# A change to a kernel

A Trainium2 kernel in raw Bass. Each change is traced through the code before it is run; then its result is given, and at the end why.

## The kernel

This version passes the check below. Parts that the changes do not touch are left out, as marked.

~~~python
from contextlib import ExitStack
import numpy as np
import concourse.bass as bass
from concourse import mybir
fp32 = mybir.dt.float32
fp32r = mybir.dt.float32r
ALU = mybir.AluOpType
ACT = mybir.ActivationFunctionType
AX = mybir.AxisListType.X
BATCH, SEQ, DIM = 64, 64, 256
ROWS = BATCH * SEQ
PART = 128
TILES = ROWS // PART
# ... lines 14 to 33 left out
MOE_TILES = {"moe0": (16, 16), "moe1": (20, 12)}
def moe_blocks(tiles, experts, top):
    return (tiles * PART * top - experts) // PART + experts
class Ticks:
    def __init__(self):
        self.n = 0
    def one(self):
        self.n += 1
        return 1
class Router:
    def __init__(self, nc, st, name, stage, h, c, EXPERTS, TOP, norm, GRP, slot=None, wk=None, expert=None, rows=None):
        sb = lambda n, s, d=fp32: st.enter_context(nc.sbuf_tensor(f"{name}_r_{n}", s, d))
        sem = lambda n: nc.alloc_semaphore(f"{name}_r_{n}")
        n = MOE_TILES[stage][h]
        self.n, self.h, self.c, self.stage, self.EXPERTS, self.TOP, self.norm, self.GRP = n, h, c, stage, EXPERTS, TOP, norm, GRP
# ... lines 49 to 69 left out
        self.wk = sb("wk", [PART, n, TOP])[:] if wk is None else wk
# ... lines 71 to 79 left out
        self.idx_ready, self.wk_ready, self.expert_ready = sem("idx"), sem("wk"), sem("expert")
# ... lines 81 to 100 left out
    def spread(self, dve, g, row):
        stats, mv, var = self.stats, self.mv, self.var
        for t in range(self.GRP):
            dve.bn_stats(stats[:, t, :], row(self.GRP * g + t)).then_inc(self.stat, self.stat_ticks.one())
        dve.wait_ge(self.stat, self.stat_ticks.n)
        for t in range(self.GRP):
            dve.bn_aggr(mv[:, t, :], stats[:, t, :]).then_inc(self.stat, self.stat_ticks.one())
# ... lines 108 to 111 left out
        else:
            dve.tensor_tensor(var[:], mv[:, :, 0], mv[:, :, 0], ALU.mult).then_inc(self.stat, self.stat_ticks.one())
            dve.wait_ge(self.stat, self.stat_ticks.n)
            dve.tensor_tensor(var[:], var[:], mv[:, :, 1], ALU.add).then_inc(self.stat, self.stat_ticks.one())
# ... lines 116 to 121 left out
    def centre(self, dve, g):
        dve.wait_ge(self.rstd_ready, g + 1)
        past(dve, self.row_ready, self.GRP * g)
        dve.scalar_tensor_tensor(out=self.shift[:], in0=self.mv[:, :, 0], scalar=-1.0, in1=self.rstd[:],
                                 op0=ALU.mult, op1=ALU.mult).then_inc(self.shift_ready, 1)
# ... lines 127 to 165 left out
    def choose(self, dve, first, tiles, graded):
        s = slice(first, first + tiles)
        E, route, ticks, top8, TOP = self.EXPERTS, self.route, self.ticks, self.top8, self.TOP
        dve.wait_ge(self.score_out, graded)
        for t in range(first, first + tiles):
            dve.max(top8[:, t, :], self.score[:, t, 0:E]).then_inc(route, ticks.one())
        dve.wait_ge(route, ticks.n)
        dve.memset(top8[:, s, TOP:8], LOWEST).then_inc(route, ticks.one())
# ... lines 174 to 176 left out
        for t in range(first, first + tiles):
            dve.match_replace(self.left[:, t, :], top8[:, t, :], self.score[:, t, :], MARK).then_inc(route, ticks.one())
        dve.wait_ge(route, ticks.n)
        dve.tensor_tensor(self.picked[:, s, :], self.left[:, s, 0:E], self.score[:, s, 0:E], ALU.not_equal
                          ).then_inc(route, ticks.one())
    def tally(self, dve):
        dve.wait_ge(self.route, self.ticks.n)
        dve.tensor_reduce(self.count[:], self.picked[:].rearrange("p t e -> p e t"), AX, ALU.add).then_inc(self.count_ready, 1)
# ... lines 185 to 197 left out
    def place(self, dve):
# ... lines 199 to 201 left out
        dve.tensor_tensor(above, self.kept[:, 0:E].unsqueeze(2).to_broadcast([PART, E, n]),
                          self.thr[:, 0:n].unsqueeze(1).to_broadcast([PART, E, n]), ALU.is_gt).then_inc(route, ticks.one())
        dve.wait_ge(route, ticks.n)
        dve.tensor_reduce(self.blocks_of[:], above, AX, ALU.add).then_inc(route, ticks.one())
        dve.wait_ge(route, ticks.n)
        dve.tensor_copy(run[0][:, pad:], self.blocks_of[:]).then_inc(route, ticks.one())
        now, d = 0, 1
        while d < E:
            dve.wait_ge(route, ticks.n)
            dve.tensor_tensor(run[1 - now][:, pad:], run[now][:, pad:], run[now][:, pad - d:pad + E - d], ALU.add
                              ).then_inc(route, ticks.one())
            now, d = 1 - now, 2 * d
        self.sums = run[now]
        dve.wait_ge(route, ticks.n)
        dve.tensor_tensor(self.base[:], run[now][:, pad:], self.blocks_of[:], ALU.subtract).then_inc(route, ticks.one())
        dve.tensor_scalar(self.ended[:], run[now][:, pad:], self.order[:], None, ALU.is_le).then_inc(route, ticks.one())
        dve.wait_ge(route, ticks.n)
        dve.tensor_scalar(self.base[:], self.base[:], float(PART), 1.0, ALU.mult, ALU.add).then_inc(route, ticks.one())
        dve.tensor_reduce(self.passed[:], self.ended[:], AX, ALU.add).then_inc(self.passed_ready, 1)
        dve.wait_ge(route, ticks.n)
        dve.tensor_tensor(self.key[:], self.kept[:, E:].rearrange("p (t e) -> p t e", e=E),
                          self.base[:].unsqueeze(1).to_broadcast([PART, n, E]), ALU.add).then_inc(route, ticks.one())
        dve.wait_ge(route, ticks.n)
        dve.tensor_tensor(self.key[:], self.key[:], self.picked[:], ALU.mult).then_inc(route, ticks.one())
        dve.wait_ge(route, ticks.n)
        for t in range(n):
            dve.max(self.top8[:, t, :], self.key[:, t, :]).then_inc(route, ticks.one())
        dve.wait_ge(route, ticks.n)
        dve.tensor_scalar_add(self.slot, self.top8[:, :, 0:self.TOP], -1.0).then_inc(self.idx_ready, 1)
    def limits(self, dve, out, more, done):
        E = self.EXPERTS
        dve.wait_ge(self.route, self.ticks.n)
        dve.tensor_scalar_add(out, self.sums[0:1, self.pad + E - self.TOP:self.pad + E], float(more)).then_inc(done, 1)
# ... lines 235 to 243 left out
    def weigh(self, dve):
        E, n, route, ticks, weight, wsum = self.EXPERTS, self.n, self.route, self.ticks, self.weight, self.wsum
        dve.wait_ge(self.exp_ready, 1)
        dve.tensor_tensor(weight[:], weight[:], self.picked[:], ALU.mult).then_inc(route, ticks.one())
        dve.wait_ge(route, ticks.n)
        dve.tensor_reduce(wsum[:], weight[:], AX, ALU.add).then_inc(route, ticks.one())
        dve.wait_ge(route, ticks.n)
        dve.reciprocal(wsum[:], wsum[:]).then_inc(route, ticks.one())
        dve.wait_ge(route, ticks.n)
        dve.tensor_tensor(weight[:], weight[:], wsum[:].unsqueeze(2).to_broadcast([PART, n, E]), ALU.mult
                          ).then_inc(route, ticks.one())
        dve.wait_ge(route, ticks.n)
        same = self.left[:, :, 0:E]
        for k in range(self.TOP):
            dve.tensor_tensor(same, self.key[:], self.top8[:, :, k:k + 1].to_broadcast([PART, n, E]), ALU.is_equal
                              ).then_inc(route, ticks.one())
            dve.wait_ge(route, ticks.n)
            dve.tensor_tensor(same, same, weight[:], ALU.mult).then_inc(route, ticks.one())
            dve.wait_ge(route, ticks.n)
            dve.tensor_reduce(self.wk[:, :, k], same, AX, ALU.add).then_inc(self.wk_ready, 1)
# ... lines 264 to 267 left out
        to = self.c["moe_rows"][self.h]
# ... lines 269 to 284 left out
    def leave(self, sp):
# ... lines 286 to 288 left out
        sp.dma_start(self.out[1], self.wk).then_inc(self.saved, 16)
# ... lines 290 to 296 left out
def stage_softmax_attention(nc, x_in, x_out, ctx, c):
    HEADS, GROUPS, KC, T, HALF, PAIRS = 16, 4, 8, 256, 2, 8
    SPLIT = 3 * KC
    LOAD, RING, KEEP = 4, 16, 4
# ... lines 301 to 303 left out
    sem = lambda n: nc.alloc_semaphore("soft_" + n)
    with st:
# ... lines 306 to 310 left out
        gate, shift = sb("gate", [PART, 1]), sb("shift", [PART, 1])
# ... lines 312 to 326 left out
        packed, sums = sb("packed", [PART, 2, T]), sb("sums", [PART, 2, T])
        rsum, on = sb("rsum", [PART, T]), sb("on", [PART, 2, T])
# ... lines 329 to 340 left out
        const_in, zeroed, gate_ready, shift_ready = sem("const_in"), sem("zeroed"), sem("gate"), sem("shift")
        ident_ready, rep_init, bias_mm = sem("ident"), sem("rep_init"), sem("bias_mm")
        x_in_s, c_in_s = ([sem(f"{n}{i}") for i in range(RING // LOAD)] for n in ("x", "c"))
# ... lines 344 to 354 left out
        stored = [sem(f"stored{i}") for i in range(KEEP)]
# ... lines 356 to 365 left out
        with nc.Block() as block:
            @block.sync
            def _(sp):
# ... lines 369 to 382 left out
                for i in every:
# ... lines 384 to 396 left out
                    if live(i - 3):
                        sp.wait_ge(xo_ready, i - 2)
                        sp.dma_start(x_out[i - 3], xo[:, (i - 3) % KEEP, :]).then_inc(stored[(i - 3) % KEEP], 16)
# ... lines 400 to 409 left out
                for s in range(KEEP):
                    sp.wait_ge(stored[s], 16 * TILES // KEEP)
# ... lines 412 to 415 left out
            def _(pool):
# ... lines 417 to 426 left out
                for i in every:
# ... lines 428 to 451 left out
                    if live(n):
# ... lines 453 to 456 left out
                        pool.tensor_tensor(roped[:], by_cos[:], by_sin[:], ALU.add).then_inc(roped_ready, 1)
# ... lines 458 to 460 left out
                    if live(t):
                        pool.wait_ge(rsum_ready, t + 1)
                        past(pool, wo_ready, t - 1)
                        pool.tensor_tensor(on[:, t % 2, :], packed[:, t % 2, :], rsum[:], ALU.mult).then_inc(on_ready, 1)
# ... lines 465 to 470 left out
            def _(act):
                act.wait_ge(const_in, 16 * NCONST)
                act.wait_ge(zeroed, 6)
                act.activation(gate[:], cols[:, 6:7], ACT.Tanh).then_inc(gate_ready, 1)
# ... lines 475 to 488 left out
                for i in every:
# ... lines 490 to 501 left out
                    if live(n):
                        act.wait_ge(low_ready, n + 1)
                        past(act, qkrot_ready, n - 1)
                        act.activation(xn[:, n % 2, :], xt[:, n % RING, :], ACT.Identity, bias=low[:], scale=rstd[:]
# ... lines 506 to 536 left out
                    if live(t):
# ... lines 538 to 541 left out
                        act.activation(y[:, t % 2, :], p_x[1][:, 0:T], ACT.Identity, bias=shift[:], scale=gate[:]
                                       ).then_inc(y_ready, 1)
            @block.vector
            def _(dve):
# ... lines 546 to 551 left out
                dve.tensor_scalar(shift[:], p_x[0][:, 7:8], cols[:, 4:5], gate[:], ALU.add, ALU.mult
                                  ).then_inc(shift_ready, 1)
                def rope(n, rotated):
# ... lines 555 to 559 left out
                    for s in range(2):
                        b = 2 * s + int(rotated)
                        dve.scalar_tensor_tensor(out=out[:, s * T:(s + 1) * T], in0=p_x[1][:, s * T:(s + 1) * T],
                                                 scalar=cols[:, b:b + 1], in1=table[:, s * T:(s + 1) * T],
                                                 op0=ALU.add, op1=ALU.mult).then_inc(done, 1)
# ... lines 565 to 576 left out
                for i in every:
                    new = i + 5
                    maxima(i, 0)
                    if live(new):
                        dve.wait_ge(x_in_s[new // LOAD % 4], 16 * (new // RING + 1))
                        dve.bn_stats(stats[:], xt[:, new % RING, :]).then_inc(stats_ready, 1)
# ... lines 583 to 596 left out
                    if live(new):
                        dve.wait_ge(rstd_ready, new + 1)
                        dve.scalar_tensor_tensor(out=low[:], in0=mv[:, 0:1], scalar=-1.0, in1=rstd[:],
                                                 op0=ALU.mult, op1=ALU.mult).then_inc(low_ready, 1)
# ... lines 601 to 614 left out
                    if live(t):
                        dve.wait_ge(pack_in[t % 2], PACK * (t // 2 + 1))
                        past(dve, on_ready, t)
                        dve.reciprocal(rsum[:], sums[:, t % 2, :]).then_inc(rsum_ready, 1)
            @block.tensor
            def _(pe):
# ... lines 621 to 663 left out
                def project(n, rotated):
# ... lines 665 to 669 left out
                    else:
                        pe.wait_ge(xn_ready, n + 1)
                        pe.wait_ge(c_in_s[n // LOAD % 4], 16 * (n // RING + 1))
# ... lines 673 to 675 left out
                    pe.matmul(p_x[1][:, T:2 * T], w_in[:, 2 + r, :], ct[:, n % RING, :], start=True, stop=True
                              ).then_inc(qkrot_ready if rotated else qk_ready, 1)
                for i in every:
# ... lines 679 to 690 left out
                    past(pe, vaug_ready, min(v, TILES))
                    past(pe, peak_ready, min(n, TILES))
# ... lines 693 to 704 left out
                    if live(v):
                        for sc in range(HALF):
                            mm = pe.matmul(p_x[0][:, sc * PART:(sc + 1) * PART],
                                           ct[:, v % RING, sc * PART:(sc + 1) * PART], w_in[:, 4, :], start=True, stop=True)
# ... lines 709 to 714 left out
                    if live(t):
                        pe.wait_ge(on_ready, t + 1)
                        past(pe, sin_done, 2 * min(i + 5, TILES))
# ... lines 718 to 720 left out
                    if routed(i - 5) or i in (RANK, RANK + 1):
                        past(pe, vaug_ready, min(i + 4, TILES))
                        past(pe, peak_ready, min(i + 2, TILES))
# ... lines 724 to 767 left out
def experts(nc, name, x_in, x_out, w_gate, w_up, w_down, c, EXPERTS, HIDDEN, TOP, norm, skip=None, then=None):
    KC = DIM // PART
    MC = HIDDEN // PART
    COUNT = MOE_TILES[name]
    EVERY = 2
    SUMS = 3 * KC // MC
    STORE_LAG, LOAD_LAG = 4, 5
    PARTS = len(COUNT)
    FIRST = [sum(COUNT[:h]) for h in range(PARTS)]
    tiles_of = lambda h: range(FIRST[h], FIRST[h] + COUNT[h])
    NEW = COUNT[1]
    GRP = 4
    GROUPS = NEW // GRP
    BLOCKS = [moe_blocks(n, EXPERTS, TOP) for n in COUNT]
    START = [sum(BLOCKS[:h]) for h in range(PARTS)]
    ALL = sum(BLOCKS)
# ... lines 784 to 787 left out
    HELD = 3 if then is None else 12
    AHEAD = MC == 1
    st = ExitStack()
    sem = lambda n: nc.alloc_semaphore(f"{name}_{n}")
    xs_rows = c["moe_rows"]
    ys_rows = [nc.dram_tensor(f"{name}_ys_rows", (SLOTS[0], DIM), fp32, kind="Internal").ap(), c["moe_ys"][0:SLOTS[1], :]]
    with st:
        def sb(n, s, d=fp32, of=st):
            return of.enter_context(nc.sbuf_tensor(f"{name}_{n}", s, d))
        own = st
        if then is not None:
            own = ExitStack()
            with ExitStack() as early:
                sb("first", [PART, LinearEarly.WEND], of=early)
                yg, xd = sb("yg", [PART, HELD, TOP, DIM], of=early), sb("xd", [PART, SUMS, DIM], of=early)
            ahead = then(nc, st)
        wk, slot_id = sb("wk", [PART, TILES, TOP]), sb("slot_id", [PART, TILES, TOP], U32)
        w_hi, w_lo = (sb(n, [PART, EXPERTS, KC, W2], fp32r, own) for n in ("w_hi", "w_lo"))
        if then is None:
# ... lines 807 to 810 left out
            yg, xd = sb("yg", [PART, HELD, TOP, DIM]), sb("xd", [PART, SUMS, DIM])
            filled = max(RAWS * KC * W2, (NEW + GRP) * DIM) - (HELD * TOP + SUMS) * DIM
# ... lines 813 to 817 left out
        if then is not None:
# ... lines 819 to 823 left out
        sk = sb("sk", [PART, SUMS, DIM]) if norm == "rms" else None
        ident = sb("ident", [PART, PART], of=own)
        g_col, gate = sb("g_col", [PART, 1], of=own), sb("gate", [PART, 1], of=own)
        expert_of, until = sb("expert_of", [1, ALL], U32, own), sb("until", [1, TOP], U32, own)
        spare = sb("spare", [1, 4], of=own)
        new = slice(FIRST[1], TILES)
        route = Router(nc, own, name, name, 1, c, EXPERTS, TOP, norm, GRP, slot_id[:, new, :], wk[:, new, :], expert_of[:, START[1]:], x_new)
        bank = lambda n: own.enter_context(nc.psum_tensor(f"{name}_{n}", [PART, CHUNK], fp32))
        p_t, p_gu, p_at, p_y = ([bank(f"{n}{i}") for i in range(2)] for n in ("pt", "pgu", "pat", "py"))
        const_in, gate_ready, table_in = sem("const_in"), sem("gate"), sem("table")
        x_in_s = [sem(f"x{g}") for g in range(GROUPS)]
        raw_in = [sem(f"raw{i}") for i in range(RAWS)]
        whi_ready, wlo_ready, gated, until_ready = sem("whi"), sem("wlo"), sem("gated"), sem("until")
        down_in = [sem(f"down{e}") for e in range(EXPERTS)]
        xs_in = [sem(f"xs{i}") for i in range(3)]
        xt_mm, xhi_ready, xlo_ready = sem("xt_mm"), sem("xhi"), sem("xlo")
        gu_mm, silu_ready, act_ready = sem("gu_mm"), sem("silu"), sem("act")
# ... lines 841 to 852 stand in the diff
        RANK = CHOOSE + 3 * GROUPS
        PLACE, MAP, WEIGH = RANK + 1, RANK + 3, RANK + 5
        if then is not None:
            own.close()
            linear = LinearAttention(ahead, st)
        LATE = FIRST[1]
        def written(eng, blocks):
            for i in range(3):
                eng.wait_ge(ys_out[i], 16 * ((blocks - i + 2) // 3))
        def combined_behind(b):
            t, rest = divmod(b - START[1] - 6, EVERY)
            return t if rest == 0 and 0 <= t < COUNT[0] and b < ALL else None
        with nc.Block() as block:
            @block.sync
            def _(sp):
# ... lines 868 to 877 left out
                    if b == START[1]:
                        sp.wait_ge(route.sent, 16 * NEW * TOP)
                    past(sp, xt_mm, b - 2)
                    sp.dma_start(xs[:, b % 3, :], xs_rows[h][n * PART:(n + 1) * PART]).then_inc(xs_in[b % 3], 16)
                def load_sum(t):
                    past(sp, stored[t % SUMS], 16 * (t // SUMS))
                    sp.dma_start(xd[:, t % SUMS, :], x_in[t]).then_inc(xd_in[t % SUMS], 16)
                    if norm == "rms":
# ... lines 886 to 892 stand in the diff
                            sp.wait_ge(stored[i], 16 * ((t - i) // SUMS + 1))
                def prepare(b):
                    if b in range(2, 2 + 2 * ahead.PIECES, 2):
                        ahead.load_weights(sp, b // 2 - 1)
                    if b == 12:
                        ahead.load_consts(sp)
                    for n in range(2):
                        if b == 13 + 2 * n:
# ... lines 901 to 904 left out
                def load_new(g):
                    at_ = FIRST[1] + GRP * g
                    sp.dma_start(x_new[:, GRP * g:GRP * (g + 1), :], x_in[at_:at_ + GRP].rearrange("t p d -> p t d")
                                 ).then_inc(x_in_s[g], 16)
                for b in range(-3, ALL):
                    if b + 3 < EXPERTS:
                        load_w(b + 3)
                    if b + 3 < ALL:
                        load_rows(b + 3)
                    if b + 3 < EXPERTS:
                        load_down(b + 3)
                    if AHEAD and b + 3 < GROUPS:
                        load_new(b + 3)
                    if not AHEAD and b + 3 == EXPERTS:
                        sp.wait_ge(wlo_ready, EXPERTS)
                        for g in range(GROUPS):
                            load_new(g)
                    if b == START[1]:
# ... lines 923 to 929 stand in the diff
                        store_sum(t)
                    if then is not None:
                        prepare(b - START[1])
                behind = [t for t in (combined_behind(b) for b in range(ALL)) if t is not None]
# ... lines 934 to 950 stand in the diff
            @block.gpsimd
            def _(pool):
                route.clear(pool)
                for g in range(GROUPS):
                    route.root(pool, g)
                if then is not None:
                    ahead.clear(pool)
                def gather(t, k):
                    apart = then is None and t >= FIRST[1]
                    if not apart:
                        past(pool, final, t - HELD + 1)
                    h = int(t >= FIRST[1])
                    pool.indirect_dma_start(
                        out=taken(t, k), out_offset=None, in_=ys_rows[h],
                        in_offset=bass.IndirectOffsetOnAxis(ap=slot_id[:, t, k:k + 1], axis=0),
                        bounds_check=SLOTS[h] - 1, oob_is_err=False
                    ).then_inc(late_in[t - FIRST[1]] if apart else yg_in[t % HELD], 16)
                route.send(pool, 0, NEW * TOP, (y_ready, PLACE, START[1] - PLACE - 4))
                pool.wait_ge(table_in, 48)
                pool.wait_ge(route.sent, 16 * NEW * TOP)
                written(pool, START[1])
                for t in tiles_of(0):
                    for k in range(TOP):
                        if AHEAD:
                            pool.wait_ge(y_ready, START[1] + TOP * t + k)
                        gather(t, k)
                if then is not None:
                    ahead.root(pool, 0)
                    written(pool, ALL)
                    for t in tiles_of(1):
# ... lines 981 to 988 left out
                for k in reversed(range(TOP)):
                    stored_to = pool.value_load(until[0:1, TOP - 1 - k:TOP - k], min_val=START[1] + 4, max_val=ALL + 3)
                    pool.wait_ge(y_ready, stored_to)
                    pool.tensor_tensor(spare[0:1, 0:1], route.half_neg[0:1, 0:1], route.half_neg[0:1, 0:1], ALU.add).then_inc(reached, 1)
                    pool.wait_ge(reached, TOP - k)
                    for t in tiles_of(1):
                        gather(t, k)
            @block.scalar
            def _(act):
# ... lines 998 to 1000 left out
                for dst, src in zip((slot_id[:, 0:COUNT[0], :], wk[:, 0:COUNT[0], :], expert_of[:, 0:BLOCKS[0]]), c[name + "_tables"]):
# ... lines 1002 to 1004 left out
                act.activation(gate[:], g_col[:], ACT.Tanh).then_inc(gate_ready, 1)
# ... lines 1006 to 1029 left out
                for b in range(-2, ALL + 2):
                    if b + 2 < EXPERTS:
                        high(b + 2)
                    if b + 2 < ALL:
# ... lines 1034 to 1037 left out
                    if 0 <= b + 1 < ALL:
# ... lines 1039 to 1042 left out
                    if 0 <= b < ALL:
# ... lines 1044 to 1054 left out
                    if then is not None and b - START[1] in range(16, 16 + 2 * ahead.PIECES, 2):
                        ahead.high(act, (b - START[1] - 16) // 2)
                if then is not None:
                    linear.scalar(act, lambda: written(act, ALL))
            @block.vector
            def _(dve):
                sums = Ticks()
                def low(e):
                    for k in range(KC):
                        dve.wait_ge(whi_ready, KC * e + k + 1)
                        if norm == "layer":
                            op = dve.tensor_tensor(w_lo[:, e, k, :], raw[:, e % RAWS, k, :], w_hi[:, e, k, :].bitcast(fp32), ALU.subtract)
                        else:
                            op = dve.scalar_tensor_tensor(out=w_lo[:, e, k, :], in0=raw[:, e % RAWS, k, :], scalar=route.norm_w[:, k:k + 1],
                                                          in1=w_hi[:, e, k, :].bitcast(fp32), op0=ALU.mult, op1=ALU.subtract)
                    op.then_inc(wlo_ready, 1)
                route.prepare(dve)
                def routing(b):
# ... lines 1073 to 1084 left out
                        route.place(dve)
                        route.limits(dve, until[:], START[1] + 3, until_ready)
                    if b == WEIGH:
                        route.weigh(dve)
                        if norm == "layer":
                            dve.wait_ge(route.wk_ready, TOP)
                            dve.tensor_scalar(wk[:], wk[:], gate[:], None, ALU.mult).then_inc(gated, 1)
                            dve.wait_ge(gated, 1)
                def combine(t):
                    dve.wait_ge(xd_in[t % SUMS], (32 if norm == "rms" else 16) * (t // SUMS + 1))
                    if then is None and t >= FIRST[1]:
                        dve.wait_ge(late_in[t - FIRST[1]], 16 * TOP)
                    else:
                        dve.wait_ge(yg_in[t % HELD], 16 * TOP * (t // HELD + 1))
                    row = xd[:, t % SUMS, :]
                    for k in range(TOP):
                        past(dve, added, sums.n if k else 0)
                        op = dve.scalar_tensor_tensor(out=row, in0=taken(t, k), scalar=wk[:, t, k:k + 1], in1=row,
                                                      op0=ALU.mult, op1=ALU.add)
                        if norm == "layer" and k == TOP - 1:
                            op.then_inc(final, 1)
                        else:
                            op.then_inc(added, sums.one())
                    if norm == "rms":
                        dve.wait_ge(added, sums.n)
                        dve.scalar_tensor_tensor(out=row, in0=row, scalar=gate[:], in1=sk[:, t % SUMS, :],
                                                 op0=ALU.mult, op1=ALU.add).then_inc(final, 1)
                dve.wait_ge(table_in, 48)
                dve.wait_ge(gate_ready, 1)
                for b in range(-2, ALL + 1):
                    if b + 2 < EXPERTS:
                        low(b + 2)
                    if b + 2 < ALL:
# ... lines 1118 to 1121 left out
                    if 0 <= b + 1 < ALL:
                        dve.wait_ge(silu_ready, b + 2)
                        past(dve, at_mm, b)
                        dve.tensor_tensor(act_f[:, (b + 1) % 2, :], silu[:, (b + 1) % 2, :],
                                          p_gu[(b + 1) % 2][:, HIDDEN:W2], ALU.mult).then_inc(act_ready, 1)
# ... lines 1127 to 1132 left out
                    t = combined_behind(b)
                    if t is not None:
                        combine(t)
                    if then is not None and b - START[1] in range(17, 17 + 2 * ahead.PIECES, 2):
                        ahead.low(dve, (b - START[1] - 17) // 2)
                    if then is not None and b == ALL - 8:
                        ahead.statistics(dve, 0)
                    if then is not None and b == ALL - 2:
                        ahead.normalise(dve, 0)
                if then is not None:
                    linear.vector(dve, lambda n: combine(LATE + n) if LATE + n < TILES else None)
                    return
# ... lines 1145 to 1152 stand in the diff
                pe.wait_ge(table_in, 48)
                def routing(b):
                    bank = p_y[b % 2]
                    for i in range(2):
                        g = behind(b, TURN + i)
                        if g is not None:
                            past(pe, y_ready, b - 1)
                            route.turn(pe, GRP * g + 2 * i, 2, bank, ident[:])
# ... lines 1161 to 1189 left out
                def up(b, e):
# ... lines 1191 to 1195 left out
                    for k in range(KC):
                        hi, lo = (w[:, bass.ds(e, 1), k, :].rearrange("p a h -> p (a h)") for w in (w_hi, w_lo))
# ... lines 1198 to 1220 left out
                for b in range(-2, ALL + 1):
                    if b + 2 < ALL:
                        turn_rows(b + 2)
                    if 0 <= b + 1 < ALL:
# ... lines 1225 to 1230 left out
                    if 0 <= b < ALL:
# ... lines 1232 to 1235 left out
                if then is not None:
                    pe.wait_ge(y_ready, ALL)
# ... lines 1238 to 1250 left out
class LinearEarly:
    KC, TPC, HEADS, HC, F = 2, CHUNK // PART, 16, 16, 64
    PAIRS, HALF = HEADS // 2, 4
    E = HC + 1
    WQ, WK, WV, WFQ, WFK, WEND = 0, 512, 1024, 1536, 2048, 2560
    PIECES = 5
    def __init__(self, nc, st, x_in, x_out, ctx, c):
        sb = lambda n, s, d=fp32: st.enter_context(nc.sbuf_tensor(f"la_{n}", s, d))
        sem = lambda n: nc.alloc_semaphore(f"la_{n}")
        KC, TPC, PAIRS, WEND, E = self.KC, self.TPC, self.PAIRS, self.WEND, self.E
        self.nc, self.x_in, self.x_out, self.ctx, self.c = nc, x_in, x_out, ctx, c
        self.held_w = c["held_w"] = sb("held_w", [PART, HELD_W])
        self.w_hi, self.w_lo = (sb(n, [PART, WEND], fp32r) for n in ("w_hi", "w_lo"))
        self.w_out = sb("w_out", [PART, KC, DIM])
        self.ident, self.cols, self.mask = sb("ident", [PART, PART]), sb("cols", [PART, 8]), sb("mask", [PART, TILES])
# ... lines 1266 to 1286 left out
    def load(self, sp, n, k):
        src = (self.x_in, self.ctx)[k]
# ... lines 1289 to 1293 left out
    def low(self, dve, i):
        dve.wait_ge(self.whi_ready, i + 1)
        dve.tensor_tensor(self.w_lo[:, self.part(i)], self.held_w[:, self.part(i)], self.w_hi[:, self.part(i)].bitcast(fp32), ALU.subtract
# ... lines 1297 to 1317 left out
    def normalise(self, dve, n):
        dve.wait_ge(self.rstd_ready, n + 1)
        past(dve, self.t_ready, self.TPC * n)
        for t in range(self.TPC):
            dve.tensor_scalar(self.hn[:, t, :], self.rows[:, n % 2, 0, t, :], self.mv[:, t, 0:1], self.rstd[:, t:t + 1],
                              ALU.subtract, ALU.mult).then_inc(self.hn_ready, 1)
class LinearAttention:
    def __init__(self, early, st):
        nc, x_in, x_out, c = early.nc, early.x_in, early.x_out, early.c
        KC, TPC, HEADS, HC, F, E = early.KC, early.TPC, early.HEADS, early.HC, early.F, early.E
        PAIRS, HALF = early.PAIRS, early.HALF
        WQ, WK, WV, WFQ, WFK = early.WQ, early.WK, early.WV, early.WFQ, early.WFK
        held_w, w_hi, w_lo, w_out = early.held_w, early.w_hi, early.w_lo, early.w_out
# ... lines 1331 to 1334 left out
        sem = lambda n: nc.alloc_semaphore(f"la_{n}")
        t_hi, t_lo = (sb(n, [PART, 2, 2, KC, CHUNK], fp32r) for n in ("t_hi", "t_lo"))
        gate = sb("gate", [PART, 1])
# ... lines 1338 to 1341 left out
        on, o_t = sb("on", [PART, 2, DIM]), sb("o_t", [PART, 2, DIM])
# ... lines 1343 to 1346 left out
        gate_ready = sem("gate")
# ... lines 1348 to 1355 left out
        stored = [sem(f"stored{i}") for i in range(2)]
# ... lines 1357 to 1370 left out
        def sync(sp, beside, landed):
            for ch in steps:
                if ch.n == 1:
                    landed(TILES - 1)
# ... lines 1375 to 1382 left out
                for t in range(TPC):
# ... lines 1384 to 1386 left out
                    if r.live:
                        sp.dma_start(xr[:, r.slot, :], x_in[r.n]).then_inc(xr_s[r.slot], 16)
                        sp.wait_ge(xo_ready, r.n + 1)
                        sp.dma_start(x_out[r.n], xo[:, r.slot, :]).then_inc(stored[r.slot], 16)
            for s in range(2):
                sp.wait_ge(stored[s], 16 * TILES // 2)
            sp.wait_ge(next_in, 16 * 4)
        def scalar(act, finished):
            act.wait_ge(const_in, 16 * 6)
            act.activation(gate[:], cols[:, 4:5], ACT.Tanh).then_inc(gate_ready, 1)
# ... lines 1397 to 1427 left out
        def vector(dve, beside):
# ... lines 1429 to 1431 left out
            for ch in steps:
                new = ch.plus(1)
                for t in range(TPC):
                    now, r1, r2, r4 = Row(ch, t), Row(ch, t - 1), Row(ch, t - 2), Row(ch, t - 4)
                    for half in range(2):
                        if now.live:
                            dve.wait_ge(kf_mm, 2 * now.n + half + 1)
                            past(dve, kv_mm, 2 * (now.n - 1))
                            dve.tensor_scalar(kf[:, now.slot, half * CHUNK:(half + 1) * CHUNK], p_k[:], 0.0,
                                              mask[:, bass.ds(now.n, 1)], ALU.max, ALU.mult).then_inc(kf_ready, 1)
# ... lines 1442 to 1448 left out
                        if now.live and half == 0:
                            dve.wait_ge(v_mm, now.n + 1)
                            for b in range(2):
                                p = slice(64 * b, 64 * b + 64)
                                dve.tensor_tensor(vb[p, now.slot, :, :, b, 0:HC],
                                                  p_v[p, 0:DIM].rearrange("p (a h e) -> p a h e", a=PAIRS, h=2),
                                                  bv[p].rearrange("p (a h e) -> p a h e", a=PAIRS, h=2), ALU.add
# ... lines 1456 to 1467 left out
                        for m in due(t, half, *QK) if live(new) else ():
                            dve.wait_ge(qkhi_ready, 4 * new.n + m + 1)
                            dve.scalar_tensor_tensor(out=qk_lo[:, new.slot, m, :], in0=p_p[m % 2][:],
                                                     scalar=cols[:, m:m + 1],
                                                     in1=qk_hi[:, new.slot, m, :].bitcast(fp32),
                                                     op0=ALU.add, op1=ALU.subtract).then_inc(qklo_ready, 1)
                        if r4.live and half == 1:
                            dve.wait_ge(y_mm, r4.n + 1)
                            past(dve, stored[r4.slot], 16 * r4.turn)
                            past(dve, xo_ready, r4.n)
                            dve.tensor_tensor(y[:], p_y[:, DIM:2 * DIM], bo[:], ALU.add).then_inc(y_ready, 1)
                            dve.wait_ge(y_ready, r4.n + 1)
                            dve.wait_ge(xr_s[r4.slot], 16 * (r4.turn + 1))
                            dve.scalar_tensor_tensor(out=xo[:, r4.slot, :], in0=y[:], scalar=gate[:],
                                                     in1=xr[:, r4.slot, :], op0=ALU.mult, op1=ALU.add).then_inc(xo_ready, 1)
                        if r2.live:
# ... lines 1484 to 1487 left out
                            sums = p_q[:, 0:HALF * 2 * E].rearrange("p (a h e) -> p a h e", a=HALF, h=2)
                            dve.tensor_scalar_add(den[:], sums[:, :, :, HC], 1e-8).then_inc(den_ready, 1)
# ... lines 1490 to 1492 left out
                            dve.tensor_tensor(on[:, r2.slot, half * PART:(half + 1) * PART].rearrange("p (a h e) -> p a h e", a=HALF, h=2),
                                              sums[:, :, :, 0:HC], rden[:].unsqueeze(3).to_broadcast([PART, HALF, 2, HC]),
                                              ALU.mult).then_inc(on_ready, 1)
# ... lines 1496 to 1603 left out
def _layout_linear_attention(a):
    f = np.float32
    wq, wk, wv, wo = (np.asarray(a[f"L1_xattn_W{n}"]) for n in "qkvo")
# ... lines 1607 to 1623 left out
QHEADS, KVHEADS, HD, RQ = 32, 8, 64, 4
def stage_causal_attention(nc, x_in, z_out, c):
    KC, PAIRS, TPC, M5 = 2, 4, CHUNK // PART, RQ + 1
    PIECE = 1024
    ZB = 3
    WQ, WK, WV, WO, WEND = 0, 4096, 5120, 6144, 10240
# ... lines 1630 to 1635 left out
    sem = lambda n: nc.alloc_semaphore(f"ca_{n}")
    with st:
# ... lines 1638 to 1641 left out
        w_hi, w_lo = (sb(n, [PART, WEND], fp32r) for n in ("w_hi", "w_lo"))
# ... lines 1643 to 1652 left out
        top, sums, rsum = (sb(n, [PART, 16]) for n in ("top", "sums", "rsum"))
# ... lines 1654 to 1674 left out
        stored = [sem(f"stored{i}") for i in range(2)]
# ... lines 1676 to 1681 left out
        def scaled(n):
            out, at = [], n * PIECE
            while at < (n + 1) * PIECE:
                if at < WK:
                    k, end = divmod(at - WQ, QHEADS * HD)[0], (at // (QHEADS * HD) + 1) * QHEADS * HD
                elif at < WO:
                    k, end = (at - WK) // (KVHEADS * HD) % KC, (at // (KVHEADS * HD) + 1) * KVHEADS * HD
                else:
                    k, end = None, WEND
                end = min(end, (n + 1) * PIECE)
# ... lines 1692 to 1713 left out
        with nc.Block() as block:
            @block.sync
            def _(sp):
                def load_x(ch):
                    if ch >= ZB:
                        for h in range(2):
                            sp.wait_ge(stored[h], 16 * (ch - ZB + 1))
# ... lines 1721 to 1729 left out
                for n in steps:
# ... lines 1731 to 1744 left out
                    if summed(n) is not None:
                        old, h = summed(n)
                        sp.wait_ge(zn_ready, 2 * old + h + 1)
                        sp.dma_start(z_out[old * TPC + 2 * h:old * TPC + 2 * h + 2].rearrange("t p d -> p t d"),
                                     z[:, old % ZB, 2 * h:2 * h + 2, :]).then_inc(stored[h], 16)
# ... lines 1750 to 1753 left out
                for h in range(2):
                    sp.wait_ge(stored[h], 16 * CHUNKS)
                route.finish(sp)
            @block.gpsimd
            def _(pool):
# ... lines 1759 to 1764 left out
                def add(u, m):
                    p = M5 * u + m
                    pool.wait_ge(cos_done, p + 1)
                    pool.wait_ge(sin_done, p + 1)
                    pool.tensor_tensor(qk[:, u % 2, m, :], qk[:, u % 2, m, :], q_swap[:, p % 2, :], ALU.add
                                       ).then_inc(qk_ready, 1)
# ... lines 1771 to 1795 left out
            def _(act):
# ... lines 1797 to 1873 left out
            def _(dve):
                dve.wait_ge(const_in, 16 * NCONST)
                dve.tensor_tensor(twice_r[:].rearrange("p (h k) -> p h k", h=2),
                                  ident[:, 0:SEQ].unsqueeze(1).to_broadcast([PART, 2, SEQ]),
                                  ident[:, SEQ:PART].unsqueeze(1).to_broadcast([PART, 2, SEQ]), ALU.add).then_inc(const_r, 1)
# ... lines 1879 to 1891 left out
                def statistics(ch, norm):
# ... lines 1893 to 1904 left out
                    if norm == 2:
                        dve.tensor_tensor(var_eps[:], mv[:, :, 0], mv[:, :, 0], ALU.mult).then_inc(square, 1)
                        dve.wait_ge(square, 2 * ch + 1)
                        dve.tensor_tensor(var_eps[:], var_eps[:], var, ALU.add).then_inc(square, 1)
# ... lines 1909 to 1911 left out
                def normalise(ch):
                    dve.wait_ge(rstd_ready, 2 * ch + 1)
                    for t in range(TPC):
                        rows = z[:, ch % ZB, t, :]
                        dve.tensor_scalar(rows, rows, mv[:, t, 0:1], rstd[:, t:t + 1],
                                          ALU.subtract, ALU.mult).then_inc(z_ready, 1)
                def rope(u, m, swapped_halves):
# ... lines 1919 to 1928 left out
                    dve.tensor_tensor(out.rearrange("p (b s) -> p b s", s=SEQ), src.rearrange("p (b s) -> p b s", s=SEQ),
                                      tab[int(m == RQ)][:].unsqueeze(1).to_broadcast([PART, CHUNK // SEQ, SEQ]),
                                      ALU.mult).then_inc(done, 1)
                for n in steps:
# ... lines 1933 to 1955 left out
                    if live(n):
                        dve.wait_ge(prob_ready, n + 1)
                        dve.tensor_reduce(sums[:], groups(sm[:, n % 2, :]), AX, ALU.add).then_inc(sum_ready, 1)
                        dve.wait_ge(sum_ready, n + 1)
                        past(dve, pn_ready, n)
                        dve.reciprocal(rsum[:], sums[:]).then_inc(rsum_ready, 1)
# ... lines 1962 to 2006 left out
            def _(pe):
# ... lines 2008 to 2172 left out
def _layout_causal_attention(a):
# ... lines 2174 to 2181 left out
    wq, wk, wv, wo = (np.asarray(a[f"L1_ffn_w{n}"]) for n in "qkvo")
# ... lines 2183 to 2189 left out
def stage_experts(nc, name, x_in, x_out, w_gate, w_up, w_down, c, EXPERTS, HIDDEN, TOP, norm, skip=None):
# ... lines 2191 to 2230 left out
~~~

## The check

Each version is built for the chip and then run in the instruction-level simulator with its race detector on. The run must end, and the outputs must be finite and agree with the reference within bounds. A version can fail by a data race, a semaphore race, a deadlock, NaN or inf, wrong values, a read of memory that it has not written, or a refusal by the build. The simulator fills memory that was never written with NaN and refuses most reads of bytes that still belong to an earlier tile.

## Change 1, to the kernel above

~~~diff
--- before.py
+++ after.py
@@ -841,12 +841,17 @@
         at_mm, at_ready, y_mm, y_ready = sem("at_mm"), sem("at"), sem("y_mm"), sem("y")
         ys_out = [sem(f"ys{i}") for i in range(3)]
         yg_in = [sem(f"yg{i}") for i in range(HELD)]
+        late_x = [sem(f"late_x{i}") for i in range(COUNT[1])] if then is None else None
         late_in = [sem(f"late{i}") for i in range(COUNT[1])] if then is None else None
         reached = sem("reached")
         xd_in = [sem(f"xd{i}") for i in range(SUMS)]
         added, final = sem("added"), sem("final")
         stored = [sem(f"stored{i}") for i in range(SUMS)]
         late_rows = [w_hi[:, t, :, :].bitcast(fp32).rearrange("p c (n d) -> p (c n) d", d=DIM) for t in range(COUNT[1])] if then is None else None
+        late_sums = [w_lo[:, t, 0, 0:DIM].bitcast(fp32) for t in range(COUNT[1])] if then is None else None
+        late_skip = [w_lo[:, t, 1, 0:DIM].bitcast(fp32) for t in range(COUNT[1])] if then is None else None
+        RING = FIRST[1] if then is None else TILES
+        sum_of = lambda t: late_sums[t - FIRST[1]] if t >= RING else xd[:, t % SUMS, :]
         taken = lambda t, k: late_rows[t - FIRST[1]][:, k, :] if then is None and t >= FIRST[1] else yg[:, t % HELD, k, :]
         behind = lambda b, first: next((g for g in range(GROUPS) if b == first + 3 * g), None)
         MEASURE, SCALE, TURN, GRADE, CHOOSE = ((-2 if AHEAD else EXPERTS - 1) + i for i in (0, 1, 2, 4, 5))
@@ -886,7 +891,7 @@
                         sp.dma_start(sk[:, t % SUMS, :], skip[t]).then_inc(xd_in[t % SUMS], 16)
                 def store_sum(t):
                     sp.wait_ge(final, t + 1)
-                    sp.dma_start(x_out[t], xd[:, t % SUMS, :]).then_inc(stored[t % SUMS], 16)
+                    sp.dma_start(x_out[t], sum_of(t)).then_inc(stored[t % SUMS], 16)
                 def landed(t):
                     for i in range(SUMS):
                         if t >= i:
@@ -923,7 +928,7 @@
                         for t in range(SUMS):
                             load_sum(t)
                     t = combined_behind(b - LOAD_LAG)
-                    if t is not None and t + SUMS < TILES:
+                    if t is not None and t + SUMS < RING:
                         load_sum(t + SUMS)
                     t = combined_behind(b - STORE_LAG)
                     if t is not None:
@@ -934,17 +939,21 @@
                 for t in behind:
                     if t not in [combined_behind(b - STORE_LAG) for b in range(ALL)]:
                         store_sum(t)
-                    if t not in [combined_behind(b - LOAD_LAG) for b in range(ALL)] and t + SUMS < TILES:
+                    if t not in [combined_behind(b - LOAD_LAG) for b in range(ALL)] and t + SUMS < RING:
                         load_sum(t + SUMS)
                 def last_sum(n):
                     t = LATE + n
                     if t < TILES:
                         store_sum(t)
-                        if t + SUMS < TILES:
+                        if t + SUMS < RING:
                             load_sum(t + SUMS)
                 if then is not None:
                     linear.sync(sp, last_sum, landed)
                 else:
+                    sp.wait_ge(reached, 1)
+                    for t in tiles_of(1):
+                        sp.dma_start(sum_of(t), x_in[t]).then_inc(late_x[t - FIRST[1]], 16)
+                        sp.dma_start(late_skip[t - FIRST[1]], skip[t]).then_inc(late_x[t - FIRST[1]], 16)
                     for n in range(COUNT[1]):
                         last_sum(n)
                 landed(TILES - 1)
@@ -1145,8 +1154,24 @@
                 for n in range(ALL - 3, ALL):
                     dve.wait_ge(ys_out[n % 3], 16 * (n // 3 + 1))
                     dve.memset(spare[0:1, 1 + n % 3:2 + n % 3], 0.0).then_inc(y_ready, 1)
-                for t in tiles_of(1):
-                    combine(t)
+                def add(t, k):
+                    dve.wait_ge(late_in[t - FIRST[1]], 16 * (TOP - k))
+                    if k == TOP - 1:
+                        dve.wait_ge(late_x[t - FIRST[1]], 32)
+                    else:
+                        dve.wait_ge(added, sums.n - COUNT[1] + 1)
+                    dve.scalar_tensor_tensor(out=sum_of(t), in0=taken(t, k), scalar=wk[:, t, k:k + 1], in1=sum_of(t),
+                                             op0=ALU.mult, op1=ALU.add).then_inc(added, sums.one())
+                def end(t, newer):
+                    dve.wait_ge(added, sums.n - newer)
+                    dve.scalar_tensor_tensor(out=sum_of(t), in0=sum_of(t), scalar=gate[:], in1=late_skip[t - FIRST[1]],
+                                             op0=ALU.mult, op1=ALU.add).then_inc(final, 1)
+                for k in reversed(range(TOP)):
+                    for t in tiles_of(1):
+                        add(t, k)
+                        if k == 0 and t > FIRST[1]:
+                            end(t - 1, 1)
+                end(TILES - 1, 0)
             @block.tensor
             def _(pe):
                 pe.wait_ge(const_in, 32)
~~~

### Trace

1. The diff, hunk by hunk.
   - Setup: 12 new semaphores `late_x`; `late_sums[t]` and `late_skip[t]`, aliases of `w_lo[:, t, 0 or 1, 0:DIM]`; `RING`; `sum_of`.
   - `store_sum`: the source becomes `sum_of(t)`.
   - Main SP loop: `load_sum` stops at `RING`.
   - SP tail: `load_sum` stops at `RING` there too. A new wait on `reached` and 24 DMAs follow, filling `late_sums` and `late_skip`.
   - Vector tail: `combine(t)` over `tiles_of(1)` becomes `add(t, k)` by descending k, plus `end`. It uses `late_in`, `late_x`, `added`, `final`.

2. Scope. With `then` set, `RING = TILES`, so `sum_of` is always `xd` and the old bounds stand; only the other call changes. `MOE_TILES` names two stages, and the 20/12 split is taken for the call without `then`. In that case `RING = 20`, late tiles are 20..31, and `late_*` indices run 0..11. The new tail uses `skip` and `late_skip` unconditionally, which suits the "rms" form. The call line is left out.

3. Operands. `w_lo` is `[PART, EXPERTS, KC, W2]` in fp32r, with KC = 2 because DIM is 256. `W2` holds gate and up, at least 256 columns since `HIDDEN // PART` is at least 1. So `0:DIM` fits, and slots c = 0 and c = 1 do not overlap. The fp32 bitcast keeps the element size. All vector operands start at partition 0, in SBUF, so no cross-quadrant input arises. No SBUF is added. The total semaphore count against the 256 on the core, of which some are reserved, cannot be formed, because many allocations are left out.

4. Does the SP load overwrite `w_lo` slots that the tensor engine still reads? `up` indexes `w_hi` and `w_lo` by the same expert. SP waits `reached >= 1`. Pool makes that increment after `pool.wait_ge(y_ready, stored_to)` for k = TOP-1, with `until[0]`, which is `sums[E-TOP] + START[1] + 3`. At that point every block of experts up to E-TOP has its y. The gathers start at the same point and already overwrite `w_hi[:, 0..11]`, so the `w_lo` slots have the same release. The size of E is not printed; the choice of slots 0..11 is safe when the last TOP-1 experts lie at 12 or above. The pairing of `hi, lo` in `up` ties the two reads together, so no separate lo reader appears in the printed lines.

5. Are sums and skips there before their use? Tile 20: two DMAs put 32 on `late_x[0]`, and `add(20, TOP-1)` waits 32, the full total. Later adds and `end` on that tile follow this wait on the same queue. SP reaches the loads after its block loop; the `reached` increment does not need the late sums. There is no cycle.

6. The vector chain. Let sums.n be S just before an add. The previous add to the same tile was 12 adds earlier, so its tick is S - 11. The wait is `sums.n - COUNT[1] + 1` = S - 11, exact for the first tile, a middle tile and the last. At k = 0, `end(20, 1)` is issued after `add(21, 0)`; its wait S - 1 is the tick of `add(20, 0)`. `end(31, 0)` waits S. `end` increments `final`, not `added`, so it does not shift the distance. `final` rises in tile order, 21 for tile 20 and 32 for tile 31, matching `store_sum`'s `final, t + 1`.

7. Stores. Late stores may now have several DMAs in flight on one `stored[t % SUMS]`, because the ring loads no longer separate them. Does any partial wait look at those? `load_sum` runs only for t < 20, before any late store is issued. `landed(TILES - 1)` waits for the total of each semaphore, which only all stores together can give. This closes.

8. `late_in`. The old `combine` waited `late_in[t - FIRST[1]], 16 * TOP`, the complete total. The new line is `dve.wait_ge(late_in[t - FIRST[1]], 16 * (TOP - k))`: 16 for k = TOP-1, 32 for k = TOP-2, and so on.
   The increments come from `gather(t, k)`, with `late_in[t - FIRST[1]] if apart`, 16 each. For tile 20, the gather of k = TOP-1 and that of k = TOP-2 share `late_in[0]`.
   Can the second be in flight while the first has not landed? Between the two, Pool issues the other 11 gathers, then `value_load`, `wait_ge(y_ready, stored_to)`, a tiny add, and `wait_ge(reached, TOP - k)`. None of these waits on `late_in`, nor on anything that follows a vector wait on it.

9. Could `y_ready` supply that order indirectly? Its last three increments are the `spare` memsets after `ys_out`, which precede the first `add` in the vector queue. The earlier ones belong to block outputs. So the second gather can be released with `late_in[0]` anywhere from 0 to 16. Queue order does not help: the DMA page of the Trainium skill says each of 16 engines posts its own +1 and that DMAs through one engine or queue are not ordered in completion. It warns that two in-flight DMAs sharing a semaphore can satisfy a threshold meant for the first.
   Concretely, 12 increments from the first gather and 4 from the second give 16, and `add(20, TOP-1)` reads `taken(20, TOP-1)` with rows still missing. The same holds for all 12 tiles.

10. Is the hazard absent if TOP is 1? The name `reversed(range(TOP))`, the `until` array of TOP entries and the branch `if k == TOP - 1 ... else` point to TOP above 1. With any such TOP the first threshold is partial while a later increment is unordered with the wait. The printed ring semaphores behave differently: `yg_in` waits for all TOP gathers of a tile, and its next use in a slot is held by `past(pool, final, ...)`.

11. Weighing. The arithmetic of `added`, `final` and the `w_lo` release closes. The intermediate threshold on `late_in` does not: different gathers on one semaphore can meet it, and no wait separates them. The semaphore fault would be met at the wait itself, before a wrong value could show. The unseen semaphore total and E are smaller risks. The forecast is a semaphore race on `late_in`; a pass would need the detector to treat Pool's gathers as completing in issue order.

Verdict before the run: it fails with a semaphore race (chance of passing: 24 in 100).

### Result

The version failed with a semaphore race.

~~~text
SemaphoreRace: DVE (I-42013) waits for semaphore $187 moe1_late0 >= 16, which can be met by Pool (I-38108) (incremented it to 16) and also by Pool (I-38252) (incremented it to 64): on hardware the wait may pass after either.
~~~

## Trying a fix

Steps 8 and 9 found this. `moe1_late0` is `late_in[0]`; 16 is both the threshold of `add(20, TOP-1)` and the total after I-38108, the k = TOP-1 gather. I-38252 brings 64, so TOP is 4 and it is the k = 0 gather.

~~~diff
--- before.py
+++ after.py
@@ -967,5 +967,7 @@
                 def gather(t, k):
                     apart = then is None and t >= FIRST[1]
-                    if not apart:
+                    if apart:
+                        past(pool, late_in[t - FIRST[1]], 16 * (TOP - 1 - k))
+                    else:
                         past(pool, final, t - HELD + 1)
                     h = int(t >= FIRST[1])
~~~

Each late gather is now issued only after the earlier gathers of its tile have delivered their full increments. Every increment that a vector threshold leaves out therefore follows those it counts, for all 12 tiles and every k. No semaphore or space is added. Pool waits only for its own earlier DMAs, so no cycle arises. The remaining risk is a fault hidden until now, in the `w_lo` release or the lagged waits on `added`; a pass is likely. Chance of passing: 86 in 100.

The patched version passed the check.

The pass confirms that ordering each late gather after the landing of its tile's earlier ones removes the race, though the patched version was not run on a chip. The patch cures the fault and keeps the per-round adds and the per-tile thresholds. It gives up the overlap of one tile's gathers: in a later round Pool issues a tile's gather only once that tile's earlier gathers have landed. No other printed place needs the same mend.

## Why change 1 failed

The Trainium skill's DMA page gives the rule: each engine posts its own +1, so DMAs in flight on one semaphore can fill a threshold together. Where a `>=` wait counts DMAs' increments, as here, an increment that it does not count is safe only when it is ordered after that wait or after the increments that it counted. The add could read `taken(t, k)` before its rows land, so a chip can compute wrong values; that was not run. Before the change `16 * TOP` left no increment uncounted.

The trace in hindsight. The forecast was right. Steps 8 and 9 decided it and hold. Step 10's doubt about TOP is settled, because an increment brings the semaphore to 64, which is four gathers of 16.

The recount agrees with the rest: 12 tiles, 24 loads, and an `added` wait at S - 11 for the add 12 earlier. The patched version keeps the `w_lo` reuse, the `added` distances and the late stores, so those passed the simulator. Step 4's expert count rests on left-out lines, and the pass does not settle it for a chip.

To carry over. When a consumer that waited for the full total of several DMAs on one semaphore is changed to start after each DMA, check that nothing lets a later DMA's increments fill an earlier threshold. Give each such DMA its own semaphore, or issue the later DMA only after the earlier one's full count has arrived or after the consumer's wait for it has passed.
